# A change to a kernel

A Trainium2 kernel in raw Bass. Each change is traced through the code before it is run; then its result is given, and at the end why.

## The inputs

From the reference program:

~~~python
kernel_name = 'mk_seq_postln_d1_jaxref_r4_934021'
_drawn_inputs = setup_inputs
def setup_inputs(seed: int=0):
    np.random.seed(seed)
    _w = jnp.asarray
    def _L0_attn_setup():
        import jax, jax.numpy as jnp
        import numpy as np
        B, T, D_MODEL = (2, 256, 256)
        H, DEPTH = (8, 5)
        DH = D_MODEL // H
        key = jax.random.key(seed)
        k_x, k_wp, k_bp, k_wv, k_wo = jax.random.split(key, 5)
        x = jax.random.normal(k_x, (B, T, D_MODEL), dtype=jnp.float32)
        Wp = jax.random.normal(k_wp, (D_MODEL, H * DEPTH), dtype=jnp.float32) * 0.02
        bp = jnp.zeros((H * DEPTH,), dtype=jnp.float32)
        Wv = jax.random.normal(k_wv, (D_MODEL, D_MODEL), dtype=jnp.float32) * 0.02
        Wo = jax.random.normal(k_wo, (D_MODEL, D_MODEL), dtype=jnp.float32) * 0.02
        return {'x': x, 'Wp': Wp, 'bp': bp, 'Wv': Wv, 'Wo': Wo}
    _L0_attn_in = _L0_attn_setup()
    def _L0_ffn_setup():
        import jax, jax.numpy as jnp
        import numpy as np
        DIM = 256
        HIDDEN = 768
        SCALE = 1.0 / 127.0
        def _dequant(w_int, dtype):
            return w_int.astype(dtype) * jnp.asarray(SCALE, dtype)
        key = jax.random.key(seed)
        k_x, k_g, k_u, k_d = jax.random.split(key, 4)
        x = jax.random.normal(k_x, (4, 512, DIM), dtype=jnp.float32)
        w_gate = jax.random.randint(k_g, (HIDDEN, DIM), -127, 128, dtype=jnp.int32)
        w_up = jax.random.randint(k_u, (HIDDEN, DIM), -127, 128, dtype=jnp.int32)
        w_down = jax.random.randint(k_d, (DIM, HIDDEN), -127, 128, dtype=jnp.int32)
        return {'x': x, 'w_gate': w_gate, 'w_up': w_up, 'w_down': w_down}
    _L0_ffn_in = _L0_ffn_setup()
    _d = {'L0_attn_x': _L0_attn_in['x'], 'L0_attn_Wp': _L0_attn_in['Wp'], 'L0_attn_bp': _L0_attn_in['bp'], 'L0_attn_Wv': _L0_attn_in['Wv'], 'L0_attn_Wo': _L0_attn_in['Wo'], 'L0_ffn_w_gate': _L0_ffn_in['w_gate'], 'L0_ffn_w_up': _L0_ffn_in['w_up'], 'L0_ffn_w_down': _L0_ffn_in['w_down']}
    _x0 = _d['L0_attn_x']
    _d['L0_attn_x'] = jax.random.normal(jax.random.fold_in(jax.random.key(seed), 1), (8, 1024, 256), dtype=_x0.dtype)
    del _x0
    return _d
def setup_inputs(seed=0):
    import zlib
    import numpy as np
    out = dict(_drawn_inputs(seed))
    spreads = {'L0_attn_bp': (0.0, 0.8)}
    factors = {'L0_attn_Wp': 8.0, 'L0_attn_Wv': 4.439, 'L0_attn_Wo': 4.431}
    for name, (base, spread) in spreads.items():
        noise = np.random.default_rng([zlib.crc32(name.encode()), seed]).standard_normal(out[name].shape)
        drawn = base * np.exp(spread * noise) if base else spread * noise
        out[name] = jnp.asarray(drawn.astype(out[name].dtype))
    for name, factor in factors.items():
        out[name] = (out[name] * factor).astype(out[name].dtype)
    return out
~~~

## The kernel

This version passes the check below. Parts that the changes do not touch are left out, as marked.

~~~python
from contextlib import ExitStack
import concourse.bass as bass
from concourse import mybir
P = 128
ALU = mybir.AluOpType
ACT = mybir.ActivationFunctionType
AX = mybir.AxisListType
F32 = mybir.dt.float32
F16 = mybir.dt.float16
BF16 = mybir.dt.bfloat16
I32 = mybir.dt.int32
RMAX = bass.bass_isa.ReduceOp.max
DEPTH = 5
NF = 2 ** DEPTH
QUANT = 1.0 / 127.0
EPS = 1e-5
CH = 512
P_SLOTS = 3
HSLOTS = 3
LAG = 2
def seq_postln_kernel(nc, x, xT, Wp, bp, Wv, Wo, wgT, wuT, wdT, out):
    B, T, D = x.shape
    H = Wp.shape[1] // DEPTH
    DH = D // H
    F = wgT.shape[1]
    NT = T // P
    KD = D // P
    NG = H // 4
    NC = T // CH
    TC = CH // P
    M1 = F // P
    HD = H * DEPTH
    HT = NT // 2
    VZ = D + HD
    assert DH == 32 and NF == 32 and KD == 2 and NG == 2 and NC == 2 and M1 == 6 and NT == 8
    CHUNKS = [(c, g) for c in range(NC) for g in range(NG)]
    STEPS = [(q, c, g, j) for q, (c, g) in enumerate(CHUNKS) for j in range(TC * (c + 1))]
    NS = len(STEPS)
    NQ = len(CHUNKS)
    DIAG = [i for i, (q, c, g, j) in enumerate(STEPS) if j >= TC * c]
    LAST = {q: max(i for i, s in enumerate(STEPS) if s[0] == q) for q in range(NQ)}
    GROUP_END = {g: max(i for i, s in enumerate(STEPS) if s[2] == g) + 1 for g in range(NG)}
    GATES = NC * M1
    STACK_DMAS = 4 * 2
    def gate_pair(d, n):
        return [("gate", d, n), ("tanh", d, n), ("up", d, n), ("hidden", d, n)]
    def halves(d, n):
        return [("hid_hi", d, n), ("hid_lo", d, n)]
    def turn_x1(d, c):
        return [(kind, d, c, k) for k in range(KD) for kind in ("turn_x1", "split_x1")]
    def turn_f(d, g, c):
        return [("turn_f", d, g, c), ("phi", d, g, c)]
    def vz(d, *tiles):
        return [(kind, d, t) for t in tiles for kind in ("vz", "vz_out")]
    def project(d, c):
        return [(kind, d, c, s) for s in range(2) for kind in ("project", "residual")]
    def down(d, c, s):
        return [("down", d, c, s), ("ffn_residual", d, c, s)]
    def norm(ln, d, c):
        return [("stats", ln, d, c), ("rsqrt", ln, d, c)]
    BETWEEN = {
# ... lines 62 to 87 left out
    BATCH_AT = {"stats": 2, "rsqrt": 2, "apply": 2}
    def between(b, i):
        found = []
        for what, *n in BETWEEN[i]:
            at = BATCH_AT.get(what, 1) - 1
            n[at] += b
            if 0 <= n[at] < B and (what not in ("load_x", "load_xT") or n[at] > 0):
                found += [(what, *n)]
        return found
    def first_projections():
        plan = [("scale",)]
        for h in range(2):
            plan += vz(0, *range(HT * h, HT * (h + 1))) + [("bias", 0, h), ("squash", 0, h), ("features", 0, h)]
        for c in range(NC):
            for g in range(NG):
                plan += turn_f(0, g, c)
        plan += [("phi_store", 0, 0), ("stack", 0, 0), ("phi_store", 0, 1), ("load_xT", 1)]
        return plan
    def attention(s):
        b, i = divmod(s, NS)
        plan = []
        if b < B:
            plan += [("scores", b, i), ("exps", b, i)]
            if i in DIAG:
                plan += [("mask", b, i)]
            if s == 0:
                plan += [("weights",)]
        plan += between(b, i)
        if LAG <= s < B * NS + LAG:
            b, i = divmod(s - LAG, NS)
            plan += [("weigh", b, i)] + [("normalise", b, q) for q in range(NQ) if LAST[q] == i]
        return plan
    SLOTS_ALL = (B + 1) * NS
    PLAN = first_projections()
    for s in range(SLOTS_ALL):
        PLAN += attention(s)
    FIRST_GATE = min(n for n, e in enumerate(PLAN) if e[0] == "gate")
    MISC, misc_uses = {}, [0, 0]
    for what, *n in PLAN:
        if what in ("scale", "vz", "turn_f", "project", "turn_x1", "gate", "up", "down"):
            k = len(MISC) % 2
            MISC[(what, *n)] = (k, misc_uses[k])
            misc_uses[k] += 1
    NORM = {tuple(n): at for at, n in enumerate([n for what, *n in PLAN if what == "stats"])}
    with ExitStack() as ctx:
        def sb(name, shape, dt):
            return ctx.enter_context(nc.sbuf_tensor(name, shape, dt))
        def sem(name):
            return ctx.enter_context(nc.semaphore(name))
        xT_sb = sb("xT_sb", [P, KD, T], F32)
        x_sb = sb("x_sb", [P, NT, D], F32)
        vz_sb = sb("vz_sb", [P, 2, NT, VZ], F32)
        z_sb = sb("z_sb", [P, NT, HD], F32)
# ... lines 141 to 155 left out
        WN = KD * F
        HB = M1 * CH // 2
# ... lines 158 to 163 left out
        w_int = [work[:, n * WN:(n + 1) * WN].bitcast(I32) for n in range(3)]
        w_rest = work[:, 3 * WN:4 * WN]
        wvp_sb = sb("wvp_sb", [P, KD, VZ], F32)
        bp_sb = sb("bp_sb", [P, HD], F32)
        wo_sb = sb("wo_sb", [P, KD, D], F32)
        w_parts = sb("w_parts", [P, 3, 3, WN], BF16)
# ... lines 170 to 178 left out
        w_max = sb("w_max", [P, 4], F32)
        w_gmax = sb("w_gmax", [P, 4], F32)
        rest_max = sb("rest_max", [P, 3], F32)
# ... lines 182 to 187 left out
        slot = [ctx.enter_context(nc.psum_tensor(f"slot{n}", [P, 2, CH], F32)) for n in range(2)]
        ctx_ps = ctx.enter_context(nc.psum_tensor("ctx_ps", [P, CH], F32))
        den_ps = ctx.enter_context(nc.psum_tensor("den_ps", [P, CH], F32))
        misc = [ctx.enter_context(nc.psum_tensor(f"misc{n}", [P, CH], F32)) for n in range(2)]
        xT_in = sem("xT_in")
        x_in = sem("x_in")
        weights_in = sem("weights_in")
        ints_in = sem("ints_in")
        wo_in = sem("wo_in")
        phi_stored = [sem(f"phi{g}_stored") for g in range(NG)]
        stacks_in = [sem(f"stacks{g}_in") for g in range(NG)]
# ... lines 199 to 202 left out
        misc_filled = [sem(f"misc{n}_filled") for n in range(2)]
        misc_drained = [sem(f"misc{n}_drained") for n in range(2)]
        slot_filled = [sem(f"slot{n}_filled") for n in range(2)]
        slot_drained = [sem(f"slot{n}_drained") for n in range(2)]
        z_ready = sem("z_ready")
        u_ready = sem("u_ready")
        feat_ready = sem("feat_ready")
        phi_hi_ready = sem("phi_hi_ready")
# ... lines 211 to 227 left out
        split_step = sem("split_step")
        w_max_ready = sem("w_max_ready")
# ... lines 230 to 232 left out
        phi_dram = nc.dram_tensor("phi_dram", (2, H * NF, T), F16, kind="Internal").ap()
        x_v = x.rearrange("b (t p) d -> b p t d", p=P)
        xT_v = xT.rearrange("b (k p) t -> b p k t", p=P)
# ... lines 236 to 238 left out
        def _(sp):
            def load_xT(b):
                k, n = MISC["vz", b - 1, NT - 1]
                sp.wait_ge(misc_filled[k], n + 1)
                sp.dma_start(xT_sb[:, :, :], xT_v[b, :, :, :]).then_inc(xT_in, 16)
            def load_x(b):
                k, n = MISC["project", b - 1, 1, 1]
                sp.wait_ge(misc_drained[k], n + 1)
                sp.dma_start(x_sb[:, :, :], x_v[b, :, :, :]).then_inc(x_in, 16)
            def phi_store(b, g):
                for c in range(NC):
                    k, n = MISC["turn_f", b, g, c]
                    sp.wait_ge(misc_drained[k], n + 1)
                if b >= 1:
                    sp.wait_ge(stacks_in[g], 16 * STACK_DMAS * b)
                for r, part in enumerate((phi_hi, phi_lo)):
                    sp.dma_start(phi_dram[r, g * P:(g + 1) * P, :], part[:, g, :]).then_inc(phi_stored[g], 16)
            def stack(b, g):
                if b >= 1:
                    sp.wait_ge(slot_filled[1], NS * (b - 1) + GROUP_END[g])
                sp.wait_ge(phi_stored[g], 16 * 2 * (b + 1))
                for q in range(4):
                    for dest, r in ((key_stack, q // 2), (query_stack, q % 2)):
                        sp.dma_start(dest[32 * q:32 * q + 32, 4 * g:4 * g + 4, :],
                                     phi_dram[r, g * P:(g + 1) * P, :].rearrange("(h p) n -> p h n", p=NF))\
                            .then_inc(stacks_in[g], 16)
            def store(b, c):
                sp.wait_ge(ln_done, TC * (NORM[1, b, c] + 1))
                sp.dma_start(out_v[b, :, TC * c:TC * (c + 1), :],
                             x1[:, TC * c:TC * (c + 1), :]).then_inc(out_stored[c], 16)
            sp.dma_start(xT_sb[:, :, :], xT_v[0, :, :, :]).then_inc(xT_in, 16)
            sp.dma_start(wvp_sb[:, :, 0:D], Wv.rearrange("(k p) n -> p k n", p=P)).then_inc(weights_in, 16)
            sp.dma_start(wvp_sb[:, :, D:VZ], Wp.rearrange("(k p) n -> p k n", p=P)).then_inc(weights_in, 16)
            sp.dma_start(bp_sb[:, :], bp.rearrange("(a n) -> a n", a=1).partition_broadcast(P)).then_inc(weights_in, 16)
            for n, w in enumerate((wgT, wuT)):
                sp.dma_start(w_int[n].rearrange("p (k n) -> p k n", k=KD),
                             w.rearrange("(k p) n -> p k n", p=P)).then_inc(ints_in, 16)
            sp.dma_start(w_int[2].rearrange("p (m n) -> p m n", m=M1),
                         wdT.rearrange("(m p) n -> p m n", p=P)).then_inc(ints_in, 16)
            sp.dma_start(wo_sb[:, :, :], Wo.rearrange("(k p) n -> p k n", p=P)).then_inc(wo_in, 16)
            sp.dma_start(x_sb[:, :, :], x_v[0, :, :, :]).then_inc(x_in, 16)
            for what, *n in PLAN:
                if what == "load_xT":
                    load_xT(*n)
                elif what == "load_x":
                    load_x(*n)
                elif what == "phi_store":
                    phi_store(*n)
                elif what == "stack":
                    stack(*n)
                elif what == "store":
                    store(*n)
            for c in range(NC):
                sp.wait_ge(out_stored[c], 16 * B)
        @block.gpsimd
        def _(pool):
            pool.memset(ident[:, :], 0.0).then_inc(ident_ready, 1)
            pool.memset(neg_half[:, :], -0.5).then_inc(consts_ready, 1)
            pool.memset(ones[:, :], 1.0).then_inc(consts_ready, 1)
            pool.wait_ge(ident_ready, 1)
            pool.affine_select(out=ident[:, :], in_=ident[:, :], compare_op=ALU.not_equal, fill=1.0,
                               base=0, pattern=[[-1, P]], channel_multiplier=1).then_inc(ident_ready, 1)
            def mask(b, i):
                q, c, g, j = STEPS[i]
                off = P * j - CH * c
                s = NS * b + i
                for p in range(2):
                    pool.wait_ge(slot_drained[p], s + 1)
                tile = probs[:, s % P_SLOTS, :, off:off + P]
                pool.affine_select(out=tile, in_=tile, compare_op=ALU.is_ge, fill=0.0, base=0,
                                   pattern=[[0, 4], [1, P]], channel_multiplier=-1).then_inc(masked, 1)
            def rsqrt(ln, b, c):
                pool.wait_ge(var_ready, NORM[ln, b, c] + 1)
                pool.tensor_tensor(rstd[:, :], var_eps[:, :], neg_half[:, :], ALU.pow).then_inc(rstd_ready, 1)
            def hidden_lo(b, n):
                pool.wait_ge(hid_hi_ready, GATES * b + n + 1)
                pool.tensor_tensor(hid_lo[:, n % M1, :], hid[:, n % HSLOTS, :],
                                   hid_hi[:, n % M1, :], ALU.subtract).then_inc(hid_lo_ready, 1)
            for what, *n in PLAN:
                if what == "mask":
                    mask(*n)
                elif what == "rsqrt":
                    rsqrt(*n)
                elif what == "hid_lo":
                    hidden_lo(*n)
                elif what == "weights":
                    pool.wait_ge(w_max_ready, 4)
                    pool.partition_all_reduce(w_gmax[:, :], w_max[:, :], P, RMAX).then_inc(w_gmax_ready, 1)
        @block.scalar
        def _(act):
            def vz_out(b, t):
                k, n = MISC["vz", b, t]
                act.wait_ge(misc_filled[k], n + 1)
                act.activation(vz_sb[:, b % 2, t, :], misc[k][:, 0:VZ], ACT.Copy).then_inc(misc_drained[k], 1)
            def squash(b, h):
                act.wait_ge(z_ready, 2 * b + h + 1)
                act.activation(u_sb[:, HT * H * h:HT * H * (h + 1), :].rearrange("p a d -> p (a d)"),
                               z_sb[:, HT * h:HT * (h + 1), :].rearrange("p t n -> p (t n)"),
                               ACT.Tanh, scale=0.5).then_inc(u_ready, 1)
            def phi_high(b, g, c):
                k, n = MISC["turn_f", b, g, c]
                act.wait_ge(misc_filled[k], n + 1)
                if b == 0 and g == 0 and c == 0:
                    act.wait_ge(scale_ready, 1)
                if b >= 1 and c == 0:
                    act.wait_ge(phi_stored[g], 16 * 2 * b)
                act.activation(phi_hi[:, g, CH * c:CH * (c + 1)], misc[k][:, :], ACT.Copy,
                               scale=feat_scale[:, 0:1]).then_inc(phi_hi_ready, 1)
            def exps(b, i):
                q, c, g, j = STEPS[i]
                off = max(P * j - CH * c, 0)
                s = NS * b + i
                if s >= P_SLOTS:
                    act.wait_ge(pv_done, s - P_SLOTS + 1)
                for p in range(2):
                    act.wait_ge(slot_filled[p], s + 1)
                    act.activation(probs[:, s % P_SLOTS, 2 * p:2 * p + 2, off:CH],
                                   slot[p][:, :, off:CH], ACT.Exp).then_inc(slot_drained[p], 1)
            def x1_high(b, c, k2):
                k, n = MISC["turn_x1", b, c, k2]
                act.wait_ge(misc_filled[k], n + 1)
                act.activation(x1T_hi[:, k2, CH * c:CH * (c + 1)], misc[k][:, :],
                               ACT.Copy).then_inc(x1T_hi_ready, 1)
            def gate_tanh(b, n):
                k, u = MISC["gate", b, n]
                act.wait_ge(misc_filled[k], u + 1)
                act.activation(tanh_g[:, n % 2, :], misc[k][:, :], ACT.Tanh,
                               scale=0.5 * QUANT).then_inc(tanh_ready, 1)
            def hidden_hi(b, n):
                k, u = MISC["up", b, n]
                act.wait_ge(misc_drained[k], u + 1)
                act.activation(hid_hi[:, n % M1, :], hid[:, n % HSLOTS, :], ACT.Copy).then_inc(hid_hi_ready, 1)
            for what, *n in PLAN:
                if what == "vz_out":
                    vz_out(*n)
                elif what == "squash":
                    squash(*n)
                elif what == "phi":
                    phi_high(*n)
                elif what == "exps":
                    exps(*n)
                elif what == "split_x1":
                    x1_high(*n)
                elif what == "tanh":
                    gate_tanh(*n)
                elif what == "hid_hi":
                    hidden_hi(*n)
        @block.vector
        def _(dve):
            def bias_add(b, h):
                for t in (HT * (h + 1) - 2, HT * (h + 1) - 1):
                    k, n = MISC["vz", b, t]
                    dve.wait_ge(misc_drained[k], n + 1)
                dve.tensor_tensor(z_sb[:, HT * h:HT * (h + 1), :], vz_sb[:, b % 2, HT * h:HT * (h + 1), D:VZ],
                                  bp_sb[:, :].rearrange("p (a n) -> p a n", a=1).to_broadcast([P, HT, HD]),
                                  ALU.add).then_inc(z_ready, 1)
            def features(b, h):
                rows = slice(HT * H * h, HT * H * (h + 1))
                dve.wait_ge(u_ready, 2 * b + h + 1)
                for m in range(DEPTH):
                    w = 2 ** m
                    if m >= 1:
                        dve.wait_ge(feat_ready, DEPTH * (2 * b + h) + m)
                    dve.tensor_tensor(feat[:, rows, w:2 * w], feat[:, rows, 0:w],
                                      u_sb[:, rows, m:m + 1].to_broadcast([P, HT * H, w]),
                                      ALU.mult).then_inc(feat_ready, 1)
            def phi_low(b, g, c):
                k, n = MISC["turn_f", b, g, c]
                cols = slice(CH * c, CH * (c + 1))
                dve.wait_ge(phi_hi_ready, NG * NC * b + NG * c + g + 1)
                dve.scalar_tensor_tensor(out=phi_lo[:, g, cols], in0=misc[k][:, :],
                                         scalar=feat_scale[:, 0:1], in1=phi_hi[:, g, cols],
                                         op0=ALU.mult, op1=ALU.subtract).then_inc(misc_drained[k], 1)
            def normalise(b, q):
                c, g = CHUNKS[q]
                Q = NQ * b + q
                dve.wait_ge(pv_done, NS * b + LAST[q] + 1)
                if Q >= 1:
                    dve.wait_ge(ctxT_ready, Q)
                dve.tensor_copy(ctx_raw[:, :], ctx_ps[:, :]).then_inc(ctx_out, 1)
                dve.transpose(den_turned[:, :, :].rearrange("p a n -> p (a n)"), den_ps[:, :]).then_inc(den_out, 1)
                dve.wait_ge(den_out, Q + 1)
                dve.reciprocal(den_recip[:, :, :], den_turned[:, :, 0:1]).then_inc(den_recip_ready, 1)
                dve.wait_ge(den_recip_ready, Q + 1)
                dve.transpose(den_inv[:, :].rearrange("p (a n) -> p a n", n=32),
                              den_recip[:, :, :].to_broadcast([P, CH // 32, 32])).then_inc(den_inv_ready, 1)
                dve.wait_ge(den_inv_ready, Q + 1)
                dve.wait_ge(ctx_out, Q + 1)
                dve.tensor_tensor(ctxT[:, g, :], ctx_raw[:, :], den_inv[:, :], ALU.mult)\
                    .then_inc(ctxT_ready, 1)
            def residual(b, c, s):
                k, n = MISC["project", b, c, s]
                t = TC * c + 2 * s
                if s == 0:
                    dve.wait_ge(x_in, 16 * (b + 1))
                    if b >= 1:
                        dve.wait_ge(out_stored[c], 16 * b)
                dve.wait_ge(misc_filled[k], n + 1)
                dve.tensor_tensor(x1[:, t:t + 2, :], misc[k][:, :].rearrange("p (t n) -> p t n", t=2),
                                  x_sb[:, t:t + 2, :], ALU.add).then_inc(misc_drained[k], 1)
            def ffn_residual(b, c, s):
                k, n = MISC["down", b, c, s]
                t = TC * c + 2 * s
                dve.wait_ge(misc_filled[k], n + 1)
                dve.scalar_tensor_tensor(out=x1[:, t:t + 2, :].rearrange("p t n -> p (t n)"),
                                         in0=misc[k][:, :], scalar=out_scale[:, 0:1],
                                         in1=x1[:, t:t + 2, :].rearrange("p t n -> p (t n)"),
                                         op0=ALU.mult, op1=ALU.add).then_inc(misc_drained[k], 1)
# ... lines 447 to 460 left out
            def apply(ln, b, c):
                dve.wait_ge(rstd_ready, NORM[ln, b, c] + 1)
                for t in range(TC):
                    row = x1[:, TC * c + t, :]
                    dve.tensor_scalar(row, row, mv[:, t, 0:1], rstd[:, t:t + 1],
                                      ALU.subtract, ALU.mult).then_inc(ln_done, 1)
            def x1_low(b, c, k2):
                k, n = MISC["turn_x1", b, c, k2]
                cols = slice(CH * c, CH * (c + 1))
                dve.wait_ge(x1T_hi_ready, KD * (NC * b + c) + k2 + 1)
                dve.tensor_tensor(x1T_lo[:, k2, cols], misc[k][:, :], x1T_hi[:, k2, cols],
                                  ALU.subtract).then_inc(misc_drained[k], 1)
            def hidden(b, n):
                at = GATES * b + n
                k, u = MISC["gate", b, n]
                dve.wait_ge(tanh_ready, at + 1)
                if at >= 2:
                    k2, u2 = MISC[("up", *divmod(at - 2, GATES))]
                    dve.wait_ge(misc_drained[k2], u2 + 1)
                dve.scalar_tensor_tensor(out=gated[:, n % 2, :], in0=tanh_g[:, n % 2, :], scalar=1.0,
                                         in1=misc[k][:, :], op0=ALU.add, op1=ALU.mult)\
                    .then_inc(misc_drained[k], 1)
                dve.wait_ge(misc_drained[k], u + 1)
                k, u = MISC["up", b, n]
                dve.wait_ge(misc_filled[k], u + 1)
                if at >= HSLOTS:
                    dve.wait_ge(hid_lo_ready, at - HSLOTS + 1)
                dve.scalar_tensor_tensor(out=hid[:, n % HSLOTS, :], in0=gated[:, n % 2, :],
                                         scalar=hid_scale[:, 0:1], in1=misc[k][:, :],
                                         op0=ALU.mult, op1=ALU.mult).then_inc(misc_drained[k], 1)
            def constants():
                dve.memset(feat[:, :, 0:1], 1.0)
# ... lines 493 to 498 left out
                k, n = MISC["scale",]
                dve.wait_ge(misc_filled[k], n + 1)
                dve.tensor_copy(feat_scale[:, :], misc[k][:, 0:1]).then_inc(misc_drained[k], 1)
                dve.wait_ge(misc_drained[k], n + 1)
                dve.sem_inc(scale_ready, 1)
                dve.wait_ge(weights_in, 16 * 3)
            def split_weights():
                dve.wait_ge(ints_in, 16 * 3)
                for n in range(3):
                    dve.tensor_copy(w_parts[:, n, 0, :], w_int[n]).then_inc(split_step, 1)
                    dve.tensor_reduce(w_max[:, n:n + 1], w_int[n], AX.X, ALU.max,
                                      apply_absolute_value=True).then_inc(w_max_ready, 1)
                    dve.wait_ge(split_step, 3 * n + 1)
                    dve.tensor_tensor(w_rest[:, :], w_int[n], w_parts[:, n, 0, :], ALU.subtract)\
                        .then_inc(split_step, 1)
                    dve.wait_ge(split_step, 3 * n + 2)
                    dve.tensor_reduce(rest_max[:, n:n + 1], w_rest[:, :], AX.X, ALU.max,
                                      apply_absolute_value=True).then_inc(split_step, 1)
                    dve.wait_ge(split_step, 3 * n + 3)
                dve.tensor_reduce(w_max[:, 3:4], rest_max[:, :], AX.X, ALU.max).then_inc(w_max_ready, 1)
                dve.wait_ge(w_gmax_ready, 1)
                chain = 0
                def scaled(ins):
                    nonlocal chain
                    chain += 1
                    ins.then_inc(ffn_scale_step, 1)
                    dve.wait_ge(ffn_scale_step, chain)
                scaled(dve.tensor_scalar(w_one[:, :], w_gmax[:, 0:2], 1.0, None, ALU.max))
                scaled(dve.tensor_tensor(w_prod[:, :], w_one[:, 0:1], w_one[:, 1:2], ALU.mult))
                scaled(dve.reciprocal(w_inv[:, :], w_prod[:, :]))
                scaled(dve.tensor_scalar(hid_scale[:, :], w_inv[:, :], 0.25, None, ALU.mult))
                scaled(dve.tensor_scalar(out_scale[:, :], w_prod[:, :], 2.0 * QUANT ** 3, None, ALU.mult))
                scaled(dve.tensor_scalar(wide[:, :], w_gmax[0:1, 3:4], 0.0, None, ALU.is_gt))
                rest_left = dve.value_load(wide[0:1, 0:1], min_val=0, max_val=1)
                with dve.If(rest_left == 1):
                    steps = 9
                    for n in range(3):
                        dve.tensor_tensor(w_rest[:, :], w_int[n], w_parts[:, n, 0, :], ALU.subtract)\
                            .then_inc(split_step, 1)
                        dve.wait_ge(split_step, steps + 4 * n + 1)
                        dve.tensor_copy(w_parts[:, n, 1, :], w_rest[:, :]).then_inc(split_step, 1)
                        dve.wait_ge(split_step, steps + 4 * n + 2)
                        dve.tensor_tensor(w_rest[:, :], w_rest[:, :], w_parts[:, n, 1, :], ALU.subtract)\
                            .then_inc(split_step, 1)
                        dve.wait_ge(split_step, steps + 4 * n + 3)
                        dve.tensor_copy(w_parts[:, n, 2, :], w_rest[:, :]).then_inc(split_step, 1)
                        dve.wait_ge(split_step, steps + 4 * n + 4)
                dve.end_ifs()
                dve.tensor_copy(w_one[:, :], w_gmax[:, 0:2]).then_inc(weights_split, 1)
            for what, *n in PLAN:
# ... lines 549 to 554 left out
                elif what == "phi":
                    phi_low(*n)
                elif what == "weights":
                    split_weights()
                elif what == "normalise":
                    normalise(*n)
                elif what == "residual":
# ... lines 562 to 573 left out
        def _(pe):
            def claim(*name):
                k, n = MISC[name]
                if n >= 1:
                    pe.wait_ge(misc_drained[k], n)
                return k
            def scale():
                pe.wait_ge(consts_ready, 3)
                pe.wait_ge(ident_ready, 2)
                k, _ = MISC["scale",]
                pe.matmul(misc[k][:, 0:1], scale_row[:, :], ones[0:1, 0:1], start=True, stop=True)\
                    .then_inc(misc_filled[k], 1)
                pe.wait_ge(weights_in, 16 * 3)
            def project_in(b, t):
                k = claim("vz", b, t)
                if t == 0:
                    pe.wait_ge(xT_in, 16 * (b + 1))
                for d in range(KD):
                    mm = pe.matmul(misc[k][:, 0:VZ], xT_sb[:, d, t * P:(t + 1) * P], wvp_sb[:, d, :],
                                   start=(d == 0), stop=(d == KD - 1))
                mm.then_inc(misc_filled[k], 1)
            def turn_features(b, g, c):
                pe.wait_ge(feat_ready, DEPTH * (2 * b + c + 1))
                tiles = feat[:, :, :].rearrange("p (t h) f -> p t (h f)", h=H)
                k = claim("turn_f", b, g, c)
                for t in range(TC):
                    mm = pe.transpose(misc[k][:, t * P:(t + 1) * P],
                                      tiles[:, TC * c + t, g * P:(g + 1) * P], ident[:, :])
                mm.then_inc(misc_filled[k], 1)
            def scores(b, i):
                q, c, g, j = STEPS[i]
                off = max(P * j - CH * c, 0)
                s = NS * b + i
                if c == 0 and j == 0:
                    pe.wait_ge(stacks_in[g], 16 * STACK_DMAS * (b + 1))
                for p in range(2):
                    if s >= 1:
                        pe.wait_ge(slot_drained[p], s)
                    for k in range(2):
                        h = 4 * g + 2 * p + k
                        mm = pe.matmul(slot[p][:, k, off:CH], key_stack[:, h, P * j:P * (j + 1)],
                                       query_stack[:, h, CH * c + off:CH * (c + 1)], start=True, stop=True)
                    mm.then_inc(slot_filled[p], 1)
            def weigh(b, i):
                q, c, g, j = STEPS[i]
                off = max(P * j - CH * c, 0)
                first, final = j == 0, j == TC * (c + 1) - 1
                s = NS * b + i
                if i == 0:
                    pe.wait_ge(u_ready, 2 * (b + 1))
                if i in DIAG:
                    pe.wait_ge(masked, len(DIAG) * b + DIAG.index(i) + 1)
                else:
                    for p in range(2):
                        pe.wait_ge(slot_drained[p], s + 1)
                for sums, taken in ((ctx_ps, ctx_out), (den_ps, den_out)):
                    if first and NQ * b + q >= 1:
                        pe.wait_ge(taken, NQ * b + q)
                    for k in range(4):
                        h = 4 * g + k
                        w = vz_sb[:, b % 2, j, 32 * h:32 * h + 32] if taken is ctx_out else ones[:, :]
                        mm = pe.matmul(sums[32 * k:32 * k + 32, off:CH], w,
                                       probs[:, s % P_SLOTS, k, off:CH], start=first, stop=final)
                mm.then_inc(pv_done, 1)
            def project(b, c, s):
                if s == 0:
                    pe.wait_ge(ctxT_ready, NQ * b + NG * (c + 1))
                    if b == 0 and c == 0:
                        pe.wait_ge(wo_in, 16)
                k = claim("project", b, c, s)
                for t in (2 * s, 2 * s + 1):
                    for g in range(NG):
                        mm = pe.matmul(misc[k][:, (t % 2) * D:(t % 2 + 1) * D],
                                       ctxT[:, g, t * P:(t + 1) * P], wo_sb[:, g, :],
                                       start=(g == 0), stop=(g == NG - 1))
                mm.then_inc(misc_filled[k], 1)
            def turn_x1(b, c, k2):
                pe.wait_ge(ln_done, TC * (NORM[0, b, c] + 1))
                k = claim("turn_x1", b, c, k2)
                for t in range(TC):
                    mm = pe.transpose(misc[k][:, t * P:(t + 1) * P],
                                      x1[:, TC * c + t, k2 * P:(k2 + 1) * P], ident[:, :])
                mm.then_inc(misc_filled[k], 1)
            def gate_up(what, b, n, parts):
                w = ("gate", "up").index(what)
                c, m = divmod(n, M1)
                if w == 0 and m == 0:
                    for k2 in range(KD):
                        k, u = MISC["turn_x1", b, c, k2]
                        pe.wait_ge(misc_drained[k], u + 1)
                k = claim(what, b, n)
                terms = [(a, e, d) for e in range(parts) for d in range(KD) for a in (x1T_hi, x1T_lo)]
                for at, (a, e, d) in enumerate(terms):
                    mm = pe.matmul(misc[k][:, :], w_parts[:, w, e, d * F + m * P:d * F + (m + 1) * P],
                                   a[:, d, CH * c:CH * (c + 1)], start=(at == 0), stop=(at == len(terms) - 1))
                mm.then_inc(misc_filled[k], 1)
            def down(b, c, s, parts):
                pe.wait_ge(hid_lo_ready, GATES * b + M1 * (c + 1))
                k = claim("down", b, c, s)
                for t in (2 * s, 2 * s + 1):
                    terms = [(a, e, m) for e in range(parts) for m in range(M1) for a in (hid_hi, hid_lo)]
                    for at, (a, e, m) in enumerate(terms):
                        mm = pe.matmul(misc[k][:, (t % 2) * D:(t % 2 + 1) * D],
                                       a[:, m, t * P:(t + 1) * P],
                                       w_parts[:, 2, e, m * D:(m + 1) * D],
                                       start=(at == 0), stop=(at == len(terms) - 1))
                mm.then_inc(misc_filled[k], 1)
            def walk(plan, parts=None):
                for what, *n in plan:
                    if what == "scale":
                        scale()
                    elif what == "vz":
                        project_in(*n)
                    elif what == "turn_f":
                        turn_features(*n)
# ... lines 689 to 707 left out
_OUTS = [((8, 1024, 256), 'float32')]
def kernel(L0_attn_x, L0_attn_Wp, L0_attn_bp, L0_attn_Wv, L0_attn_Wo, L0_ffn_w_gate, L0_ffn_w_up, L0_ffn_w_down):
# ... lines 710 to 722 left out
    for name, a in lay.items():
        a = _np.ascontiguousarray(a)
        arrays[f"in_{name}_dram"] = a
        args.append(nc.dram_tensor(f"in_{name}_dram", a.shape, _mybir.dt.from_np(a.dtype), kind="ExternalInput").ap())
    for i, (shape, dtype) in enumerate(_OUTS):
        dt = _mybir.dt.from_np(_np.dtype(dtype))
        args.append(nc.dram_tensor(f"out_{i}_dram", shape, dt, kind="ExternalOutput").ap())
# ... lines 730 to 733 left out
~~~

## The check

Each version is built for the chip and then run in the instruction-level simulator with its race detector on. The run must end, and the outputs must be finite and agree with the reference within bounds. A version can fail by a data race, a semaphore race, a deadlock, NaN or inf, wrong values, a read of memory that it has not written, or a refusal by the build. The simulator fills memory that was never written with NaN and refuses most reads of bytes that still belong to an earlier tile. The race detector takes semaphore waits and drains, with what follows from them, as order. Queue order serves between TensorE's matmuls and transposes, except in the row-tile case below; on another engine it does not order a compute instruction's write after an earlier compute instruction's read, whatever the distance. It also counts as data races, when nothing orders them, two engines on one PSUM bank and 32-partition quadrant, reads included; two matmuls from different row tiles of one tiling mode into one bank and quadrant; and two Pool instructions in which different Q7 cores both read or both write the same 16 partitions, the cores being counted from each operand's start partition. A wait on an engine's compute instruction covers its earlier compute instructions. Most reads of SBUF or PSUM bytes last written under another tensor's name are refused, padding included.

## Change 1, to the kernel above

~~~diff
--- before.py
+++ after.py
@@ -42,6 +42,7 @@
     GROUP_END = {g: max(i for i, s in enumerate(STEPS) if s[2] == g) + 1 for g in range(NG)}
     GATES = NC * M1
     STACK_DMAS = 4 * 2
+    SPLIT_AT = (0, 6, 10, 14)
     def gate_pair(d, n):
         return [("gate", d, n), ("tanh", d, n), ("up", d, n), ("hidden", d, n)]
     def halves(d, n):
@@ -91,18 +92,16 @@
         for what, *n in BETWEEN[i]:
             at = BATCH_AT.get(what, 1) - 1
             n[at] += b
-            if 0 <= n[at] < B and (what not in ("load_x", "load_xT") or n[at] > 0):
+            if 0 <= n[at] < B and (what not in ("load_x", "load_xT", "stack") or n[at] > 0):
                 found += [(what, *n)]
         return found
     def first_projections():
-        plan = [("scale",)]
-        for h in range(2):
-            plan += vz(0, *range(HT * h, HT * (h + 1))) + [("bias", 0, h), ("squash", 0, h), ("features", 0, h)]
-        for c in range(NC):
-            for g in range(NG):
-                plan += turn_f(0, g, c)
-        plan += [("phi_store", 0, 0), ("stack", 0, 0), ("phi_store", 0, 1), ("load_xT", 1)]
-        return plan
+        def paths(c):
+            return [("paths", 0, c), ("bias", 0, c), ("squash", 0, c), ("features", 0, c)]
+        return ([("scale",)] + paths(0) + vz(0, 0, 1) + turn_f(0, 0, 0) + [("phi_store", 0, 0, 0), ("stack", 0, 0, 0)]
+                + turn_f(0, 1, 0) + paths(1) + vz(0, 2, 3) + [("phi_store", 0, 1, 0), ("stack", 0, 1, 0)]
+                + turn_f(0, 0, 1) + turn_f(0, 1, 1) + vz(0, 4, 5, 6, 7)
+                + [("phi_store", 0, 0, 1), ("phi_store", 0, 1, 1), ("stack", 0, 0, 1), ("stack", 0, 1, 1), ("load_xT", 1)])
     def attention(s):
         b, i = divmod(s, NS)
         plan = []
@@ -110,8 +109,8 @@
             plan += [("scores", b, i), ("exps", b, i)]
             if i in DIAG:
                 plan += [("mask", b, i)]
-            if s == 0:
-                plan += [("weights",)]
+            if s in SPLIT_AT:
+                plan += [("weights", SPLIT_AT.index(s))]
         plan += between(b, i)
         if LAG <= s < B * NS + LAG:
             b, i = divmod(s - LAG, NS)
@@ -124,10 +123,11 @@
     FIRST_GATE = min(n for n, e in enumerate(PLAN) if e[0] == "gate")
     MISC, misc_uses = {}, [0, 0]
     for what, *n in PLAN:
-        if what in ("scale", "vz", "turn_f", "project", "turn_x1", "gate", "up", "down"):
+        if what in ("scale", "paths", "vz", "turn_f", "project", "turn_x1", "gate", "up", "down"):
             k = len(MISC) % 2
             MISC[(what, *n)] = (k, misc_uses[k])
             misc_uses[k] += 1
+    TURNS = {tuple(n): at for at, n in enumerate([n for what, *n in PLAN if what == "turn_f"])}
     NORM = {tuple(n): at for at, n in enumerate([n for what, *n in PLAN if what == "stats"])}
     with ExitStack() as ctx:
         def sb(name, shape, dt):
@@ -191,7 +191,12 @@
         misc = [ctx.enter_context(nc.psum_tensor(f"misc{n}", [P, CH], F32)) for n in range(2)]
         xT_in = sem("xT_in")
         x_in = sem("x_in")
-        weights_in = sem("weights_in")
+        wp_in = sem("wp_in")
+        wv_in = sem("wv_in")
+        bp_in = sem("bp_in")
+        first_xT_in = [sem(f"first_xT{c}_in") for c in range(NC)]
+        first_phi_stored = [[sem(f"first_phi{g}{c}_stored") for c in range(NC)] for g in range(NG)]
+        first_stacks_in = [[sem(f"first_stacks{g}{c}_in") for c in range(NC)] for g in range(NG)]
         ints_in = sem("ints_in")
         wo_in = sem("wo_in")
         phi_stored = [sem(f"phi{g}_stored") for g in range(NG)]
@@ -245,38 +250,50 @@
                 k, n = MISC["project", b - 1, 1, 1]
                 sp.wait_ge(misc_drained[k], n + 1)
                 sp.dma_start(x_sb[:, :, :], x_v[b, :, :, :]).then_inc(x_in, 16)
-            def phi_store(b, g):
-                for c in range(NC):
-                    k, n = MISC["turn_f", b, g, c]
+            def phi_store(b, g, c=None):
+                for half in range(NC) if c is None else (c,):
+                    k, n = MISC["turn_f", b, g, half]
                     sp.wait_ge(misc_drained[k], n + 1)
-                if b >= 1:
-                    sp.wait_ge(stacks_in[g], 16 * STACK_DMAS * b)
+                if b == 1:
+                    for half in range(NC):
+                        sp.wait_ge(first_stacks_in[g][half], 16 * STACK_DMAS)
+                elif b >= 2:
+                    sp.wait_ge(stacks_in[g], 16 * STACK_DMAS * (b - 1))
+                cols = slice(0, T) if c is None else slice(CH * c, CH * (c + 1))
+                done = phi_stored[g] if c is None else first_phi_stored[g][c]
                 for r, part in enumerate((phi_hi, phi_lo)):
-                    sp.dma_start(phi_dram[r, g * P:(g + 1) * P, :], part[:, g, :]).then_inc(phi_stored[g], 16)
-            def stack(b, g):
+                    sp.dma_start(phi_dram[r, g * P:(g + 1) * P, cols], part[:, g, cols]).then_inc(done, 16)
+            def stack(b, g, c=None):
                 if b >= 1:
                     sp.wait_ge(slot_filled[1], NS * (b - 1) + GROUP_END[g])
-                sp.wait_ge(phi_stored[g], 16 * 2 * (b + 1))
+                if c is None:
+                    sp.wait_ge(phi_stored[g], 16 * 2 * b)
+                else:
+                    sp.wait_ge(first_phi_stored[g][c], 16 * 2)
+                done = stacks_in[g] if c is None else first_stacks_in[g][c]
+                cols = slice(0, T) if c is None else slice(CH * c, CH * (c + 1))
                 for q in range(4):
                     for dest, r in ((key_stack, q // 2), (query_stack, q % 2)):
-                        sp.dma_start(dest[32 * q:32 * q + 32, 4 * g:4 * g + 4, :],
-                                     phi_dram[r, g * P:(g + 1) * P, :].rearrange("(h p) n -> p h n", p=NF))\
-                            .then_inc(stacks_in[g], 16)
+                        sp.dma_start(dest[32 * q:32 * q + 32, 4 * g:4 * g + 4, cols],
+                                     phi_dram[r, g * P:(g + 1) * P, cols].rearrange("(h p) n -> p h n", p=NF))\
+                            .then_inc(done, 16)
             def store(b, c):
                 sp.wait_ge(ln_done, TC * (NORM[1, b, c] + 1))
                 sp.dma_start(out_v[b, :, TC * c:TC * (c + 1), :],
                              x1[:, TC * c:TC * (c + 1), :]).then_inc(out_stored[c], 16)
-            sp.dma_start(xT_sb[:, :, :], xT_v[0, :, :, :]).then_inc(xT_in, 16)
-            sp.dma_start(wvp_sb[:, :, 0:D], Wv.rearrange("(k p) n -> p k n", p=P)).then_inc(weights_in, 16)
-            sp.dma_start(wvp_sb[:, :, D:VZ], Wp.rearrange("(k p) n -> p k n", p=P)).then_inc(weights_in, 16)
-            sp.dma_start(bp_sb[:, :], bp.rearrange("(a n) -> a n", a=1).partition_broadcast(P)).then_inc(weights_in, 16)
-            for n, w in enumerate((wgT, wuT)):
-                sp.dma_start(w_int[n].rearrange("p (k n) -> p k n", k=KD),
-                             w.rearrange("(k p) n -> p k n", p=P)).then_inc(ints_in, 16)
-            sp.dma_start(w_int[2].rearrange("p (m n) -> p m n", m=M1),
-                         wdT.rearrange("(m p) n -> p m n", p=P)).then_inc(ints_in, 16)
-            sp.dma_start(wo_sb[:, :, :], Wo.rearrange("(k p) n -> p k n", p=P)).then_inc(wo_in, 16)
-            sp.dma_start(x_sb[:, :, :], x_v[0, :, :, :]).then_inc(x_in, 16)
+            sp.dma_start(wvp_sb[:, :, D:VZ], Wp.rearrange("(k p) n -> p k n", p=P)).then_inc(wp_in, 16)
+            sp.dma_start(xT_sb[:, :, 0:CH], xT_v[0, :, :, 0:CH]).then_inc(first_xT_in[0], 16)
+            sp.dma_start(bp_sb[:, :], bp.rearrange("(a n) -> a n", a=1).partition_broadcast(P)).then_inc(bp_in, 16)
+            sp.dma_start(wvp_sb[:, :, 0:D], Wv.rearrange("(k p) n -> p k n", p=P)).then_inc(wv_in, 16)
+            sp.dma_start(xT_sb[:, :, CH:T], xT_v[0, :, :, CH:T]).then_inc(first_xT_in[1], 16)
+            def load_rest():
+                for n, w in enumerate((wgT, wuT)):
+                    sp.dma_start(w_int[n].rearrange("p (k n) -> p k n", k=KD),
+                                 w.rearrange("(k p) n -> p k n", p=P)).then_inc(ints_in, 16)
+                sp.dma_start(w_int[2].rearrange("p (m n) -> p m n", m=M1),
+                             wdT.rearrange("(m p) n -> p m n", p=P)).then_inc(ints_in, 16)
+                sp.dma_start(wo_sb[:, :, :], Wo.rearrange("(k p) n -> p k n", p=P)).then_inc(wo_in, 16)
+                sp.dma_start(x_sb[:, :, :], x_v[0, :, :, :]).then_inc(x_in, 16)
             for what, *n in PLAN:
                 if what == "load_xT":
                     load_xT(*n)
@@ -286,6 +303,8 @@
                     phi_store(*n)
                 elif what == "stack":
                     stack(*n)
+                    if n == [0, 1, 0]:
+                        load_rest()
                 elif what == "store":
                     store(*n)
             for c in range(NC):
@@ -321,7 +340,7 @@
                     rsqrt(*n)
                 elif what == "hid_lo":
                     hidden_lo(*n)
-                elif what == "weights":
+                elif what == "weights" and n[0] == 2:
                     pool.wait_ge(w_max_ready, 4)
                     pool.partition_all_reduce(w_gmax[:, :], w_max[:, :], P, RMAX).then_inc(w_gmax_ready, 1)
         @block.scalar
@@ -329,7 +348,8 @@
             def vz_out(b, t):
                 k, n = MISC["vz", b, t]
                 act.wait_ge(misc_filled[k], n + 1)
-                act.activation(vz_sb[:, b % 2, t, :], misc[k][:, 0:VZ], ACT.Copy).then_inc(misc_drained[k], 1)
+                cols = D if b == 0 else VZ
+                act.activation(vz_sb[:, b % 2, t, 0:cols], misc[k][:, 0:cols], ACT.Copy).then_inc(misc_drained[k], 1)
             def squash(b, h):
                 act.wait_ge(z_ready, 2 * b + h + 1)
                 act.activation(u_sb[:, HT * H * h:HT * H * (h + 1), :].rearrange("p a d -> p (a d)"),
@@ -341,7 +361,11 @@
                 if b == 0 and g == 0 and c == 0:
                     act.wait_ge(scale_ready, 1)
                 if b >= 1 and c == 0:
-                    act.wait_ge(phi_stored[g], 16 * 2 * b)
+                    if b == 1:
+                        for half in range(NC):
+                            act.wait_ge(first_phi_stored[g][half], 16 * 2)
+                    else:
+                        act.wait_ge(phi_stored[g], 16 * 2 * (b - 1))
                 act.activation(phi_hi[:, g, CH * c:CH * (c + 1)], misc[k][:, :], ACT.Copy,
                                scale=feat_scale[:, 0:1]).then_inc(phi_hi_ready, 1)
             def exps(b, i):
@@ -386,6 +410,18 @@
         @block.vector
         def _(dve):
             def bias_add(b, h):
+                if b == 0:
+                    k, n = MISC["paths", 0, h]
+                    if h == 0:
+                        dve.wait_ge(bp_in, 16)
+                    dve.wait_ge(misc_filled[k], n + 1)
+                    dve.tensor_tensor(z_sb[:, HT * h:HT * (h + 1), :],
+                                      misc[k][:, 0:HT * HD].rearrange("p (t n) -> p t n", n=HD),
+                                      bp_sb[:, :].rearrange("p (a n) -> p a n", a=1).to_broadcast([P, HT, HD]),
+                                      ALU.add).then_inc(misc_drained[k], 1)
+                    dve.wait_ge(misc_drained[k], n + 1)
+                    dve.sem_inc(z_ready, 1)
+                    return
                 for t in (HT * (h + 1) - 2, HT * (h + 1) - 1):
                     k, n = MISC["vz", b, t]
                     dve.wait_ge(misc_drained[k], n + 1)
@@ -405,7 +441,7 @@
             def phi_low(b, g, c):
                 k, n = MISC["turn_f", b, g, c]
                 cols = slice(CH * c, CH * (c + 1))
-                dve.wait_ge(phi_hi_ready, NG * NC * b + NG * c + g + 1)
+                dve.wait_ge(phi_hi_ready, TURNS[b, g, c] + 1)
                 dve.scalar_tensor_tensor(out=phi_lo[:, g, cols], in0=misc[k][:, :],
                                          scalar=feat_scale[:, 0:1], in1=phi_hi[:, g, cols],
                                          op0=ALU.mult, op1=ALU.subtract).then_inc(misc_drained[k], 1)
@@ -501,21 +537,22 @@
                 dve.tensor_copy(feat_scale[:, :], misc[k][:, 0:1]).then_inc(misc_drained[k], 1)
                 dve.wait_ge(misc_drained[k], n + 1)
                 dve.sem_inc(scale_ready, 1)
-                dve.wait_ge(weights_in, 16 * 3)
-            def split_weights():
-                dve.wait_ge(ints_in, 16 * 3)
-                for n in range(3):
-                    dve.tensor_copy(w_parts[:, n, 0, :], w_int[n]).then_inc(split_step, 1)
-                    dve.tensor_reduce(w_max[:, n:n + 1], w_int[n], AX.X, ALU.max,
-                                      apply_absolute_value=True).then_inc(w_max_ready, 1)
-                    dve.wait_ge(split_step, 3 * n + 1)
-                    dve.tensor_tensor(w_rest[:, :], w_int[n], w_parts[:, n, 0, :], ALU.subtract)\
-                        .then_inc(split_step, 1)
-                    dve.wait_ge(split_step, 3 * n + 2)
-                    dve.tensor_reduce(rest_max[:, n:n + 1], w_rest[:, :], AX.X, ALU.max,
-                                      apply_absolute_value=True).then_inc(split_step, 1)
-                    dve.wait_ge(split_step, 3 * n + 3)
-                dve.tensor_reduce(w_max[:, 3:4], rest_max[:, :], AX.X, ALU.max).then_inc(w_max_ready, 1)
+            def split_weight(n):
+                if n == 0:
+                    dve.wait_ge(ints_in, 16 * 3)
+                dve.tensor_copy(w_parts[:, n, 0, :], w_int[n]).then_inc(split_step, 1)
+                dve.tensor_reduce(w_max[:, n:n + 1], w_int[n], AX.X, ALU.max,
+                                  apply_absolute_value=True).then_inc(w_max_ready, 1)
+                dve.wait_ge(split_step, 3 * n + 1)
+                dve.tensor_tensor(w_rest[:, :], w_int[n], w_parts[:, n, 0, :], ALU.subtract)\
+                    .then_inc(split_step, 1)
+                dve.wait_ge(split_step, 3 * n + 2)
+                dve.tensor_reduce(rest_max[:, n:n + 1], w_rest[:, :], AX.X, ALU.max,
+                                  apply_absolute_value=True).then_inc(split_step, 1)
+                dve.wait_ge(split_step, 3 * n + 3)
+                if n == 2:
+                    dve.tensor_reduce(w_max[:, 3:4], rest_max[:, :], AX.X, ALU.max).then_inc(w_max_ready, 1)
+            def ffn_scales():
                 dve.wait_ge(w_gmax_ready, 1)
                 chain = 0
                 def scaled(ins):
@@ -555,7 +592,10 @@
                 elif what == "phi":
                     phi_low(*n)
                 elif what == "weights":
-                    split_weights()
+                    if n[0] < 3:
+                        split_weight(*n)
+                    else:
+                        ffn_scales()
                 elif what == "normalise":
                     normalise(*n)
                 elif what == "residual":
@@ -583,13 +623,27 @@
                 k, _ = MISC["scale",]
                 pe.matmul(misc[k][:, 0:1], scale_row[:, :], ones[0:1, 0:1], start=True, stop=True)\
                     .then_inc(misc_filled[k], 1)
-                pe.wait_ge(weights_in, 16 * 3)
+            def paths(b, h):
+                k = claim("paths", b, h)
+                if h == 0:
+                    pe.wait_ge(wp_in, 16)
+                pe.wait_ge(first_xT_in[h], 16)
+                for t in range(HT):
+                    for d in range(KD):
+                        mm = pe.matmul(misc[k][:, HD * t:HD * (t + 1)],
+                                       xT_sb[:, d, (HT * h + t) * P:(HT * h + t + 1) * P], wvp_sb[:, d, D:VZ],
+                                       start=(d == 0), stop=(d == KD - 1))
+                mm.then_inc(misc_filled[k], 1)
             def project_in(b, t):
                 k = claim("vz", b, t)
                 if t == 0:
-                    pe.wait_ge(xT_in, 16 * (b + 1))
+                    if b == 0:
+                        pe.wait_ge(wv_in, 16)
+                    else:
+                        pe.wait_ge(xT_in, 16 * b)
+                cols = D if b == 0 else VZ
                 for d in range(KD):
-                    mm = pe.matmul(misc[k][:, 0:VZ], xT_sb[:, d, t * P:(t + 1) * P], wvp_sb[:, d, :],
+                    mm = pe.matmul(misc[k][:, 0:cols], xT_sb[:, d, t * P:(t + 1) * P], wvp_sb[:, d, 0:cols],
                                    start=(d == 0), stop=(d == KD - 1))
                 mm.then_inc(misc_filled[k], 1)
             def turn_features(b, g, c):
@@ -604,8 +658,10 @@
                 q, c, g, j = STEPS[i]
                 off = max(P * j - CH * c, 0)
                 s = NS * b + i
-                if c == 0 and j == 0:
-                    pe.wait_ge(stacks_in[g], 16 * STACK_DMAS * (b + 1))
+                if j == 0 and b == 0:
+                    pe.wait_ge(first_stacks_in[g][c], 16 * STACK_DMAS)
+                elif j == 0 and c == 0:
+                    pe.wait_ge(stacks_in[g], 16 * STACK_DMAS * b)
                 for p in range(2):
                     if s >= 1:
                         pe.wait_ge(slot_drained[p], s)
@@ -619,7 +675,10 @@
                 off = max(P * j - CH * c, 0)
                 first, final = j == 0, j == TC * (c + 1) - 1
                 s = NS * b + i
-                if i == 0:
+                if b == 0 and g == 0 and j >= TC * c:
+                    k, n = MISC["vz", 0, j]
+                    pe.wait_ge(misc_drained[k], n + 1)
+                elif i == 0:
                     pe.wait_ge(u_ready, 2 * (b + 1))
                 if i in DIAG:
                     pe.wait_ge(masked, len(DIAG) * b + DIAG.index(i) + 1)
@@ -682,6 +741,8 @@
                 for what, *n in plan:
                     if what == "scale":
                         scale()
+                    elif what == "paths":
+                        paths(*n)
                     elif what == "vz":
                         project_in(*n)
                     elif what == "turn_f":
~~~

### Trace

1. Hunks in order.
 - `SPLIT_AT` is added. "stack" at batch 0 is filtered out of `between`. `first_projections` is rewritten around "paths".
 - "weights" becomes four events, at s = 0, 6, 10 and 14. MISC gains "paths", and `TURNS` is new.
 - Semaphores: `weights_in` goes. `wp_in`, `wv_in`, `bp_in`, two `first_xT_in`, four `first_phi_stored` and four `first_stacks_in` arrive.
 - SP: `phi_store` and `stack` get halves, the first loads are split, and `load_rest` follows stack(0,1,0).
 - Pool reduces at weights index 2. ACT `vz_out` takes D columns at batch 0, and the `phi_high` waits change.
 - DVE: `bias_add` reads PSUM at batch 0, `phi_low` counts by `TURNS`, and the split is cut up.
 - PE: `paths` is new, and waits change in `project_in`, `scores` and `weigh`.

2. MISC order, as (bank, use): scale (0,0), paths0 (1,0), vz0 (0,1), vz1 (1,1), turn_f 000 (0,2), turn_f 010 (1,2), paths1 (0,3), vz2 (1,3), vz3 (0,4), turn 001 (1,4), turn 011 (0,5), vz4 (1,5), vz5 (0,6), vz6 (1,6), vz7 (0,7). Each use has one drain: DVE for scale, paths and phi, ACT for vz. `claim` waits for `misc_drained[k]` >= n, so no fill meets an open reader. That count cannot be met by a later drain, because the later fill needs it first.

3. Do the engines block each other in the prologue?
 - PE fills paths0 after `wp_in` and `first_xT_in[0]`. DVE bias waits for `misc_filled[1]` >= 1 and `bp_in`, then does `sem_inc(z_ready, 1)`.
 - ACT squash runs, and features bring `feat_ready` to 5. vz0 and vz1 need `misc_drained[0]` >= 1 and `misc_drained[1]` >= 1, both from DVE.
 - turn 000 needs `feat_ready` 5 and vz0 drained. ACT reaches vz_out 0 after squash 0, which needs only paths0.
 - paths1 claims bank 0 at 3 (phi_low 000). vz3 claims it at 4 (bias 1). turn 001 needs `feat_ready` 10 and `misc_drained[1]` >= 4 (vz2, behind squash 1). No edge points backwards.

4. Is `z_ready` raised too early by the sequencer-side `sem_inc`? The Trainium skill warns that such an increment is no completion signal. Here `dve.wait_ge(misc_drained[k], n + 1)` comes first, and the add carries that increment. For paths1 the wait is 4, and the three earlier drains preceded the fill, so only the add supplies the fourth. Closed.

5. PSUM groups in `paths`: four column ranges of 40, 160 of 512, in one bank. Each `start` clears the bank's bits, not its data. Each two-matmul group ends before the next begins, so no partial sum is lost. DVE reads `misc[k][:, 0:HT*HD]` as [128,4,40], with the second input in SBUF: one PSUM tensor input, legal. z_sb[:, 4h:4h+4, :] has the same shape.

6. Who writes the weights and xT before they are read?
 - wvp_sb D:VZ is under `wp_in`, and 0:D under `wv_in` at vz t == 0. vz 0..3 read xT columns below 512, covered by the paths0 wait. vz 4..7 follow paths1, which waits for `first_xT_in[1]`.
 - Batch 1 waits for `xT_in` >= 16. load_xT(1) is the first increment of it, and it starts only after vz(0,7) is filled, behind every batch 0 reader on PE.
 - Does anything read vz_sb columns D:VZ of batch 0, now unwritten? `weigh` stops at 32*7+32 = 256, and `bias_add` returns before its old read when b == 0. From batch 1 `cols` is VZ.

7. The removed DVE wait for `weights_in` covered bp_sb. `bp_in` at h == 0 replaces it, and PE has `wp_in` and `wv_in`. The memset of feat column 0 precedes the waited tensor_copy in `constants`, so it is complete; features m = 0 may read it.

8. phi for batch 0: phi_store(0,g,c) waits for the phi_low drain, and phi_low itself waited for `phi_hi_ready` >= TURNS+1. For batch 0 TURNS is 0, 1, 2, 3, which matches ACT's plan order. The two DMAs bring `first_phi_stored[g][c]` to 32, and stack waits for 32. Its eight DMAs bring `first_stacks_in` to 128 = 16 * STACK_DMAS.

9. Batch 1 and later.
 - phi_store(1,g) waits for both `first_stacks_in[g]`, so phi_dram is no longer read, then brings `phi_stored` to 32. stack(1,g) waits for 32*1 and `slot_filled[1]` >= GROUP_END (16 or 24), then brings `stacks_in` to 128. scores(1) waits for 128*1.
 - phi_store(2) waits for 128*(2-1), and phi_high(2) for 32*(2-1). phi_high(1) waits for both first stores. phi_low overwrites phi_lo only after `phi_hi_ready`, which is behind that ACT wait.
 - The last batch, 7, expects 224 and 896, the sums of seven rounds.

10. Scores at b = 0: chunks q0 and q1 (c = 0) read key and query columns 0:512 under `first_stacks_in[g][0]`. q2 and q3 wait for [g][1] at j = 0, while the key half 0 wait was passed earlier on PE. The second-half DMAs write disjoint columns 512:1024 while the first half is read. Closed.

11. `weigh` at b = 0 no longer waits for `u_ready` 2. i = 0..3 wait for vz(0,j) drained, j = 0..3. q1 reads the same tiles. q2 j = 0..3 is old data, j = 4..7 are waited for one by one, and q3 follows. For b >= 1, i == 0 still waits for `u_ready`. The `elif` loses nothing.

12. SP: `*n` gives the list [0, 1, 0], so `n == [0, 1, 0]` holds once and `load_rest` runs. `ints_in` reaches 48, `wo_in` 16, `x_in` 16. DVE blocks for 48 at s = 0, but SP needs only turn_f(0,1,0) drained and stores landed, all earlier in DVE's order.

13. Split: waits 3n+1..3n+3 run 1..9 across the three events. w_rest is rewritten only after the reduce that reads it. `w_max_ready` reaches 4 at s = 10, and Pool waits for 4 there. Pool's masks up to i = 7 need scores only. DVE at s = 14 waits for `w_gmax_ready`. Does DVE at s = 10 depend on Pool beyond its own position? normalise(0,1), placed at s = 9, needs masks 0..7, which Pool issued before. No cycle.

14. Buffers aliasing `work` and the first gate's position lie in partly omitted lines (BETWEEN, the work views, walk). From what is printed, project(0,0) needs `ctxT_ready` 2, placed at s = 9, so residual and what follows come at s >= 10, after split 2 in DVE order. Weights are integers up to 127, exact in bf16, so the branch at s = 14 that rereads w_int is not taken. A first gate placed before s = 14 would hang; nothing printed shows that, and gates also need residual, stats, rsqrt, apply and turns first.

15. Semaphore total grows by 12. The Trainium skill gives 256 per core, and the listed ones are far fewer. No SBUF growth.

16. No fault appears. The riskiest new access is `weigh` reading vz_sb tiles while ACT may still be filling later ones. It is closed by `pe.wait_ge(misc_drained[k], n + 1)` for vz(0, j). The residual doubt is the unseen gate position against s = 14. A pass is forecast.

Verdict before the run: it passes the check (chance of passing: 87 in 100).

### Result

The version passed the check. It also gave the right result on a Trainium2 chip.

## Why change 1 passed

A near version failed with a semaphore race:

~~~text
SemaphoreRace: PE (I-4895) waits for semaphore $100 xT_in >= 16, which can be met by SP (I-53) (incremented it to 16) and also by SP (I-56) (incremented it to 32): on hardware the wait may pass after either.
~~~

From that version to this one (the hunks that bear on the fault; 4 others are left out):

~~~diff
--- before.py
+++ after.py
@@ -195,4 +195,7 @@
         wv_in = sem("wv_in")
         bp_in = sem("bp_in")
+        first_xT_in = [sem(f"first_xT{c}_in") for c in range(NC)]
+        first_phi_stored = [[sem(f"first_phi{g}{c}_stored") for c in range(NC)] for g in range(NG)]
+        first_stacks_in = [[sem(f"first_stacks{g}{c}_in") for c in range(NC)] for g in range(NG)]
         ints_in = sem("ints_in")
         wo_in = sem("wo_in")
@@ -272,8 +283,8 @@
                              x1[:, TC * c:TC * (c + 1), :]).then_inc(out_stored[c], 16)
             sp.dma_start(wvp_sb[:, :, D:VZ], Wp.rearrange("(k p) n -> p k n", p=P)).then_inc(wp_in, 16)
-            sp.dma_start(xT_sb[:, :, 0:CH], xT_v[0, :, :, 0:CH]).then_inc(xT_in, 16)
+            sp.dma_start(xT_sb[:, :, 0:CH], xT_v[0, :, :, 0:CH]).then_inc(first_xT_in[0], 16)
             sp.dma_start(bp_sb[:, :], bp.rearrange("(a n) -> a n", a=1).partition_broadcast(P)).then_inc(bp_in, 16)
             sp.dma_start(wvp_sb[:, :, 0:D], Wv.rearrange("(k p) n -> p k n", p=P)).then_inc(wv_in, 16)
-            sp.dma_start(xT_sb[:, :, CH:T], xT_v[0, :, :, CH:T]).then_inc(xT_in, 16)
+            sp.dma_start(xT_sb[:, :, CH:T], xT_v[0, :, :, CH:T]).then_inc(first_xT_in[1], 16)
             def load_rest():
                 for n, w in enumerate((wgT, wuT)):
@@ -613,5 +628,5 @@
                 if h == 0:
                     pe.wait_ge(wp_in, 16)
-                pe.wait_ge(xT_in, 16 * (h + 1))
+                pe.wait_ge(first_xT_in[h], 16)
                 for t in range(HT):
                     for d in range(KD):
@@ -623,7 +638,8 @@
                 k = claim("vz", b, t)
                 if t == 0:
-                    pe.wait_ge(xT_in, 16 if b == 0 else 16 * (b + 2))
                     if b == 0:
                         pe.wait_ge(wv_in, 16)
+                    else:
+                        pe.wait_ge(xT_in, 16 * b)
                 cols = D if b == 0 else VZ
                 for d in range(KD):
~~~

The easiest place to break is the start. Two xT halves are now loaded by separate SP DMAs, with nothing waiting between them, and `paths(0, 0)` must start on the first alone.

The near version raised `xT_in` for both halves and waited `pe.wait_ge(xT_in, 16 * (h + 1))`. The message names a PE wait for 16 that I-53 (to 16) or I-56 (to 32) can meet. These are the two half loads: they are the first two increments of `xT_in`, and the printed SP order puts two other loads (bp and Wv) between them.

The Trainium skill's DMA page gives the mechanism. A DMA's +16 comes from up to 16 engines finishing independently, so a second DMA's early increments can fill the first's count while part of its data is missing. SP issue order does not help.

Here each half has its own semaphore: `.then_inc(first_xT_in[0], 16)` and `.then_inc(first_xT_in[1], 16)`, with `pe.wait_ge(first_xT_in[h], 16)`. Only one DMA can meet each wait. `xT_in` then begins with `load_xT(1)`, issued after vz(0,7) is filled, so `pe.wait_ge(xT_in, 16 * b)` is 16 for batch 1.

The rule comes from both the message and the skill page. The same separation is made for `first_phi_stored[g][c]` and `first_stacks_in[g][c]`; no message names them in the near version.

The trace in hindsight. The forecast was right. Steps 6, 8 and 9 decided it: they recounted the new waits as 16 for xT, 32 for a first store and 128 for a first stack, and found who raises each. One clause of step 13 is false: the masks up to i = 7 do not need scores only. They wait for `slot_drained`, which `exps` raises; from s = 3 `exps` waits for `pv_done`, and `weigh` at i = 4 waits for `ctx_out` and `den_out` from normalise(0,0) on DVE. That event is placed at s = 5 and needs nothing from Pool's reduction, so step 13's conclusion of no cycle stands. Step 6 noted that `load_xT(1)` is the first increment of `xT_in`, but nowhere did the trace ask what one shared semaphore would do with two half loads in flight, which is the real risk; step 16 ranked the `weigh` read of vz_sb first. Step 14 rested on left-out lines for the first gate against s = 14; the pass shows the built order does not hang, and settles the aliasing doubt for the simulator, with the chip run giving the right result.

To carry over. When one load is split into DMAs that may be in flight together and a reader waits for the first part only, check that each part has its own semaphore, since a count of 16 on a shared one can be filled by the other DMA.
